# A change to a kernel

A Trainium2 kernel in Tile for eight cores. Each change is traced through the code before it is run; then its result is given, and at the end why.

## The reference

~~~python
import numpy as np
import jax
import jax.numpy as jnp
def _softmax(x, axis=-1):
    return jax.nn.softmax(x, axis=axis)
def _gelu(x):
    return jax.nn.gelu(x, approximate=True)
def _silu(x):
    return jax.nn.silu(x)
def _sigmoid(x):
    return jax.nn.sigmoid(x)
def _layernorm(x, axis=-1, eps=1e-05):
    m = jnp.mean(x, axis=axis, keepdims=True)
    v = jnp.var(x, axis=axis, keepdims=True)
    return (x - m) / jnp.sqrt(v + eps)
def _scatter_add(tgt, idx, src, axis=0):
    return tgt.at[idx].add(src)
def _segment_sum(src, seg, n):
    return jax.ops.segment_sum(src, seg, n)
kernel_name = 'mk_xattn_ffn_d1_seqx_r4_cef4a8'
def setup_float32(seed: int=0):
    np.random.seed(seed)
    _w = jnp.asarray
    def _rec_inputs():
        import jax
        import jax.numpy as jnp
        _rk = jax.random.key(0)
        x = 7.22e-05 + 1 * jax.random.normal(jax.random.fold_in(_rk, 1), (16, 256, 512), jnp.float32)
        _lenS = 256 - jax.random.randint(jax.random.fold_in(_rk, 7), (16,), 0, max(1, 256 // 4) + 1, jnp.int32)
        _lenS2 = 256 - jax.random.randint(jax.random.fold_in(_rk, 8), (16,), 0, max(1, 256 // 4) + 1, jnp.int32)
        _ctx_2048P = jax.random.normal(jax.random.fold_in(_rk, 11), (16, 16, 512), jnp.float32)
        _ctx_2048c = jax.random.dirichlet(jax.random.fold_in(_rk, 511), 0.3 * jnp.ones((16,), jnp.float32), (16, 256))
        _ctx_2048t = jnp.einsum('bsk,bkd->bsd', _ctx_2048c, _ctx_2048P)
        _ctx_2048t = _ctx_2048t * jax.lax.rsqrt(jnp.mean(jnp.square(_ctx_2048t)) + 1e-12) * 0.953939
        ctx_2048 = 4.13588e-05 + 0.999923 * (_ctx_2048t + 0.3 * jax.random.normal(jax.random.fold_in(_rk, 611), (16, 256, 512), jnp.float32))
        return (x, ctx_2048)
    x, ctx_2048 = _rec_inputs()
    def _L0_xattn_setup():
        import jax, jax.numpy as jnp
        import numpy as np
        N_HEADS = 16
        K_CH = 256 // N_HEADS
        SCALE = 1.0 / np.sqrt(K_CH)
        key = jax.random.key(0)
        ks = jax.random.split(key, 10)
        B, C, T = (4, 256, 512)
        Cout = 256
        xavier = lambda k, o, i: jax.random.uniform(k, (o, i), jnp.float32, -1.0, 1.0) * np.sqrt(6.0 / (o + i))
        return {'x': jax.random.normal(ks[0], (B, C, T), jnp.float32), 'c': jax.random.normal(ks[1], (B, C, T), jnp.float32), 'Wq': xavier(ks[2], C, C), 'bq': jnp.zeros((C,), jnp.float32), 'Wk': xavier(ks[3], C, C), 'bk': jnp.zeros((C,), jnp.float32), 'Wv': xavier(ks[4], C, C), 'bv': jnp.zeros((C,), jnp.float32), 'Wo': xavier(ks[5], Cout, C), 'bo': jnp.zeros((Cout,), jnp.float32)}
    _L0_xattn_all = _L0_xattn_setup()
    _L0_xattn_in = {k: v for k, v in _L0_xattn_all.items() if k in ('Wq', 'bq', 'Wk', 'bk', 'Wv', 'bv', 'Wo', 'bo')}
    del _L0_xattn_all
    def _L0_ffn_setup():
        import jax, jax.numpy as jnp
        import numpy as np
        RANK = 64
        SCALING = 1.0 / RANK
        TEMPERATURE = 1.0
        key = jax.random.key(0)
        k_x, k_a, k_b, k_w = jax.random.split(key, 4)
        B_, S, D = (4, 512, 512)
        E, R, O = (8, RANK, 512)
        x = jax.random.normal(k_x, (B_, S, D), dtype=jnp.float32)
        A = jax.random.normal(k_a, (E, R, D), dtype=jnp.float32) * (1.0 / np.sqrt(D))
        Bw = jax.random.normal(k_b, (E, O, R), dtype=jnp.float32) * 0.02
        Wr = jax.random.normal(k_w, (E, D), dtype=jnp.float32) * (1.0 / np.sqrt(D))
        br = jnp.zeros((E,), dtype=jnp.float32)
        return {'x': x, 'A': A, 'B': Bw, 'Wr': Wr, 'br': br}
    _L0_ffn_all = _L0_ffn_setup()
    _L0_ffn_in = {k: v for k, v in _L0_ffn_all.items() if k in ('A', 'B', 'Wr', 'br')}
    del _L0_ffn_all
    return {'x': x, 'ctx_2048': ctx_2048, 'L0_xattn_Wq': _L0_xattn_in['Wq'], 'L0_xattn_bq': _L0_xattn_in['bq'], 'L0_xattn_Wk': _L0_xattn_in['Wk'], 'L0_xattn_bk': _L0_xattn_in['bk'], 'L0_xattn_Wv': _L0_xattn_in['Wv'], 'L0_xattn_bv': _L0_xattn_in['bv'], 'L0_xattn_Wo': _L0_xattn_in['Wo'], 'L0_xattn_bo': _L0_xattn_in['bo'], 'L0_ffn_A': _L0_ffn_in['A'], 'L0_ffn_B': _L0_ffn_in['B'], 'L0_ffn_Wr': _L0_ffn_in['Wr'], 'L0_ffn_br': _L0_ffn_in['br']}
def reference_float32(x, ctx_2048, L0_xattn_Wq, L0_xattn_bq, L0_xattn_Wk, L0_xattn_bk, L0_xattn_Wv, L0_xattn_bv, L0_xattn_Wo, L0_xattn_bo, L0_ffn_A, L0_ffn_B, L0_ffn_Wr, L0_ffn_br):
    import jax
    import jax.numpy as jnp
    def _L0_xattn_ref(x, c, Wq, bq, Wk, bk, Wv, bv, Wo, bo):
        import jax, jax.numpy as jnp
        import numpy as np
        N_HEADS = 16
        K_CH = 256 // N_HEADS
        SCALE = 1.0 / np.sqrt(K_CH)
        B, C, T = x.shape
        H, K = (N_HEADS, K_CH)
        q = jnp.einsum('oc,bct->bot', Wq, x) + bq[None, :, None]
        k = jnp.einsum('oc,bct->bot', Wk, c) + bk[None, :, None]
        v = jnp.einsum('oc,bct->bot', Wv, c) + bv[None, :, None]
        q = q.reshape(B, H, K, T)
        k = k.reshape(B, H, K, -1)
        v = v.reshape(B, H, K, -1)
        scores = jnp.einsum('bhkt,bhks->bhts', q, k) * SCALE
        p = jax.nn.softmax(scores, axis=-1)
        out = jnp.einsum('bhts,bhks->bhkt', p, v)
        out = out.reshape(B, H * K, T)
        return jnp.einsum('oc,bct->bot', Wo, out) + bo[None, :, None]
    def _L0_ffn_ref(x, A, B, Wr, br):
        import jax, jax.numpy as jnp
        import numpy as np
        RANK = 64
        SCALING = 1.0 / RANK
        TEMPERATURE = 1.0
        batch, seq, d = x.shape
        E, out_dim = (B.shape[0], B.shape[1])
        x_flat = x.reshape(-1, d)
        logits = (x_flat @ Wr.T + br) / TEMPERATURE
        probs = jax.nn.softmax(logits, axis=-1)
        expert_idx = jnp.argmax(probs, axis=-1)
        expert_weight = jnp.max(probs, axis=-1)
        h = jnp.einsum('nd,erd->ner', x_flat, A)
        y = jnp.einsum('ner,eor->neo', h, B) * SCALING
        sel = jnp.take_along_axis(y, expert_idx[:, None, None], axis=1)[:, 0, :]
        out_flat = sel * expert_weight[:, None]
        return out_flat.reshape(batch, seq, out_dim)
    x = x + _L0_xattn_ref(_layernorm(x, axis=-1), ctx_2048, L0_xattn_Wq, L0_xattn_bq, L0_xattn_Wk, L0_xattn_bk, L0_xattn_Wv, L0_xattn_bv, L0_xattn_Wo, L0_xattn_bo)
    x = x + _L0_ffn_ref(_layernorm(x, axis=-1), L0_ffn_A, L0_ffn_B, L0_ffn_Wr, L0_ffn_br)
    return x
_drawn_inputs = setup_float32
def setup_float32(seed=0):
    import zlib
    import numpy as np
    out = dict(_drawn_inputs(seed))
    spreads = {'L0_xattn_bq': (0.0, 0.1),
     'L0_xattn_bk': (0.0, 0.8),
     'L0_xattn_bv': (0.0, 0.1),
     'L0_xattn_bo': (0.0, 0.1),
     'L0_ffn_br': (0.0, 0.8)}
    factors = {'L0_ffn_A': 8.0, 'L0_ffn_B': 8.0, 'L0_ffn_Wr': 8.0}
    for name, (base, spread) in spreads.items():
        noise = np.random.default_rng([zlib.crc32(name.encode()), seed]).standard_normal(out[name].shape)
        drawn = base * np.exp(spread * noise) if base else spread * noise
        out[name] = jnp.asarray(drawn.astype(out[name].dtype))
    for name, factor in factors.items():
        out[name] = (out[name] * factor).astype(out[name].dtype)
    return out
def setup_inputs():
    return {k: jnp.asarray(v).astype(jnp.bfloat16) for k, v in setup_float32(0).items()}
def reference(**inputs):
    out = reference_float32(**{k: v.astype(jnp.float32) for k, v in inputs.items()})
    return jax.tree.map(lambda v: v.astype(jnp.bfloat16), out)
~~~

## The kernel

This version passes the check below. Parts that the changes do not touch are left out, as marked.

~~~python
from concourse import bass, masks, mybir
from concourse.libnrt import ArmIdentity
from concourse.kernels.custom_comms.operand import get_peer_info
F32 = mybir.dt.float32
BF16 = mybir.dt.bfloat16
AF = mybir.ActivationFunctionType
ALU = mybir.AluOpType
ET = mybir.EngineType
N_ARMS = 512
SAFE_SCORE = 60.0
def input_shard_spec():
    sh = (("core_a", "core_b", "hbm"), None, None)
    return {"x": sh, "ctx_2048": sh}
def arm_routes():
# ... lines 15 to 17 left out
    for a in ids:
# ... lines 19 to 22 left out
        for r in range(1, 8):
            counts.append(get_peer_info(pa_of[(a.node_id_4, base + r)], dst).peer_dma_mask.bit_count())
        routes[int(a)] = (a.logical % 8, peer, counts)
    return routes
def kernel(tc, ins, outs):
# ... lines 28 to 32 left out
    with (
        tc.sbuf_pool(name="const", bufs=1) as cp,
        tc.sbuf_pool(name="work", bufs=2) as wp,
        tc.sbuf_pool(name="pexp", bufs=6) as pp,
        tc.psum_pool(name="ps", bufs=1) as ps_all,
    ):
        recv = [[cp.tile([128, 8, 512], BF16, name=f"recv{b}{c}") for c in range(2)] for b in range(2)]
        x_sb = [cp.tile([128, 2, 512], BF16, name=f"x{b}") for b in range(2)]
        c_sb = [cp.tile([128, 2, 512], BF16, name=f"c{b}") for b in range(2)]
        w_n = {n: cp.tile([128, 2, 256], BF16, name=f"wn_{n}") for n in "qkvo"}
        a_n = cp.tile([128, 4, 512], BF16, name="a_n")
        b_n = cp.tile([128, 4, 8, 64], BF16, name="b_n")
        wr_n = cp.tile([8, 512], BF16, name="wr_n")
        rows = {n: cp.tile([1, 256], BF16, name=f"row_{n}") for n in "qkvo"}
        row_br = cp.tile([1, 8], BF16, name="row_br")
# ... lines 48 to 55 left out
        ld(nc.sync, x_sb[0][:, 0], csrc(x, 0)[:, 0])
        ld(nc.scalar, x_sb[0][:, 1], csrc(x, 0)[:, 1])
# ... lines 58 to 64 left out
        ld(nc.sync, x_sb[1][:], csrc(x, 1))
# ... lines 66 to 68 left out
        ld(nc.sync, a_n[:], ins["L0_ffn_A"][:, :, :].rearrange("e r d -> (e r) d").rearrange("(k p) d -> p k d", p=128))
        ld(nc.sync, wr_n[:], ins["L0_ffn_Wr"][:, :])
# ... lines 71 to 74 left out
        warm = cp.tile([128, 512], BF16, name="warm")
        nc.vector.memset(warm[:], 0.0)
        one_row = cp.tile([1, 128], BF16, name="one_row")
        nc.vector.memset(one_row[:], 1.0)
        neg_half = cp.tile([128, 2], F32, name="neg_half")
        nc.vector.memset(neg_half[:], -0.5)
        ident = cp.tile([128, 128], BF16, name="ident")
        masks.make_identity(nc, ident[:])
        head_mask = cp.tile([128, 8], F32, name="head_mask")
        nc.gpsimd.memset(head_mask[:], 1.0)
        nc.gpsimd.affine_select(out=head_mask[:], in_=head_mask[:], compare_op=ALU.is_ge, fill=0.0,
                                base=0, pattern=[[-16, 8]], channel_multiplier=1)
        nc.gpsimd.affine_select(out=head_mask[:], in_=head_mask[:], compare_op=ALU.is_ge, fill=0.0,
                                base=15, pattern=[[16, 8]], channel_multiplier=-1)
# ... lines 89 to 97 stand in the diff
        bo_col = cp.tile([128, 2], F32, name="bo_col")
        br_bc = cp.tile([128, 8], F32, name="br_bc")
        v_sb = [cp.tile([128, 4, 16, 17], BF16, name=f"v{b}") for b in range(2)]
        for b in range(2):
            nc.gpsimd.memset(v_sb[b][:, :, :, 16:17], 1.0)
        kz = [cp.tile([128, 8, 512], BF16, name=f"kz{b}") for b in range(2)]
        q_sb = [cp.tile([128, 2, 512], BF16, name=f"q{b}") for b in range(2)]
        k_sb = [cp.tile([128, 2, 512], BF16, name=f"k{b}") for b in range(2)]
        head_mask_b = cp.tile([128, 8], BF16, name="head_mask_b")
        nc.gpsimd.tensor_copy(head_mask_b[:], head_mask[:])
        pair_mask = cp.tile([128, 4], F32, name="pair_mask")
        nc.gpsimd.tensor_tensor(pair_mask[:], head_mask[:, 0:4], head_mask[:, 4:8], ALU.add)
        xn1 = [cp.tile([128, 2, 512], BF16, name=f"xn{b}") for b in range(2)]
        o_sb = [[cp.tile([128, 512], BF16, name=f"osb{b}{c}") for c in range(2)] for b in range(2)]
        attnT = [[cp.tile([128, 512], BF16, name=f"attnT{b}{g}") for g in range(2)] for b in range(2)]
        def bank(i, shape, dt=F32):
            key = "_".join(str(v) for v in shape)
            return ps_all.tile(shape, dt, name=f"bank{i}_{key}_{'f' if dt == F32 else 'b'}", offset=2048 * i)
        def m_ps(shape, dt=F32):
            return bank(7, shape, dt)
        def o_psum(shape, dt=F32):
            return bank(6, shape, dt)
        def dummy(ps, n):
            for _ in range(n):
                nc.tensor.matmul(ps, warm[:, 0:128], warm[:, 0:ps.shape[1]], start=True, stop=True)
        def prep_w(n, eng, bk=7):
            ps = bank(bk, [128, 2, 256], BF16)
            for cc in range(2):
                for oc in range(2):
                    nc.tensor.transpose(ps[:, cc, oc * 128:(oc + 1) * 128], w_n[n][:, oc, cc * 128:(cc + 1) * 128], ident[:])
            eng(wT[n][:], ps[:])
        def prep_bias(bk):
            ps = bank(bk, [128, 2, 2])
            for i, n in enumerate("kq"):
                for g in range(2):
                    nc.tensor.matmul(ps[:, i, g:g + 1], rows[n][:, g * 128:(g + 1) * 128], one_row[:, 0:1], start=True, stop=True)
            nc.scalar.copy(bias_all[:], ps[:])
        def prep_bo():
            ps = m_ps([128, 2])
            for g in range(2):
                sl = slice(g * 128, (g + 1) * 128)
                nc.tensor.matmul(ps[:, g:g + 1], rows["o"][:, sl], one_row[:, 0:1], start=True, stop=False)
# ... lines 140 to 151 stand in the diff
                for k in range(4):
                    nc.tensor.transpose(ps[:, i, k * 128:(k + 1) * 128],
                                        b_n[:, k, 2 * (ec0 + i):2 * (ec0 + i) + 2, :].rearrange("p e r -> p (e r)"), ident[:])
            nc.vector.tensor_copy(bT[:, ec0:ec0 + 2], ps[:])
        def prep_small():
            ps = m_ps([128, 48])
            for g in range(2):
                nc.tensor.matmul(ps[:, g:g + 1], rows["v"][:, g * 128:(g + 1) * 128], one_row[:, 0:1], start=True, stop=True)
# ... lines 160 to 166 stand in the diff
            r = wp.tile([128, n], F32, name=f"rstd{n}")
            nc.vector.tensor_scalar(r[:], mv[:, :, 1], 1e-5, None, ALU.add)
            nc.gpsimd.tensor_tensor(r[:], r[:], neg_half[:, 0:n], ALU.pow)
            return r
        ln = {}
        def ln1_bn(b, j):
            if j == 0:
                ln[b] = (wp.tile([128, 2, 6], F32, name="ln_st2"), wp.tile([128, 2, 2], F32, name="ln_mv2"))
            nc.vector.bn_stats(ln[b][0][:, j], x_sb[b][:, j])
        def ln1_aggr(b):
            st6, mv = ln[b]
            for j in range(2):
                nc.vector.bn_aggr(mv[:, j], st6[:, j])
            ln[b] = (mv, rstd(mv, 2))
        def ln1_apply(b, js=(0, 1)):
            mv, r = ln[b]
            for j in js:
                nc.vector.tensor_scalar(xn1[b][:, j], x_sb[b][:, j], mv[:, j, 0:1], r[:, j:j + 1], ALU.subtract, ALU.mult)
        def proj_mm(n, b, g, ps, cc):
            src = c_sb[b] if n == "k" else xn1[b]
            nc.tensor.matmul(ps, wT[n][:, cc, g * 128:(g + 1) * 128], src[:, cc], start=cc == 0, stop=cc == 1)
        def proj(n, b, g):
            src = c_sb[b] if n == "k" else xn1[b]
            dst = (k_sb if n == "k" else q_sb)[b][:, g]
            ps = m_ps([128, 512])
# ... lines 192 to 194 left out
        def mk_kz(b, g, js, eng):
            for j in js:
                eng.tensor_scalar(kz[b][:, 4 * g + j], k_sb[b][:, g], pair_mask[:, j:j + 1], 0.0, ALU.mult, ALU.add)
        def proj_v(b, ss, bk=7):
            n = len(ss)
            ps = bank(bk, [128, n, 256])
            for i, s in enumerate(ss):
                for cc in range(2):
                    nc.tensor.matmul(ps[:, i], c_sb[b][:, cc, s * 128:(s + 1) * 128], wT["v"][:, cc], start=cc == 0, stop=cc == 1)
# ... lines 204 to 206 left out
        st = {}
        def emit_qk(i):
            b, g, j, c = tiles[i]
            ps = bank(2 * (i % 3), [128, 2, 512])
            for half in range(2):
                rows_ = slice(64 * half, 64 * half + 64)
                nc.tensor.matmul(ps[:, half], kz[b][rows_, 4 * g + j, c * 128:(c + 1) * 128], q_sb[b][rows_, g], start=True, stop=True)
# ... lines 214 to 218 left out
        def emit_pv(i, pt):
            b, g, j, c = tiles[i]
            jl = j % 2
            if jl == 0 and c == 0:
                st["o"] = o_psum([128, 4, 2, 2, 17])
            o_ps = st["o"]
            for half in range(2):
                for t in range(4):
                    nc.tensor.matmul(o_ps[:, t, jl, half], pt[:, half, t * 128:(t + 1) * 128], v_sb[b][:, c, 8 * g + 4 * half + j],
                                     start=(jl == 0 and c == 0 and half == 0 and t == 0),
                                     stop=(jl == 1 and c == 3 and half == 1 and t == 3), skip_group_check=True)
            if c == 3:
                if j == 0:
                    st["an"] = st["an", b, g] = wp.tile([128, 4, 2, 4, 16], BF16, name="attn_n")
                if i == len(tiles) - 5:
                    divide(st["an"], o_ps, j, [0])
                elif i == len(tiles) - 1:
                    divide(st["an"], o_ps, j - 1, [1])
                elif i == 31:
                    later.append(lambda: divide(st["an"], o_ps, j - 1, [0, 1]))
                elif jl == 1:
                    src = wp.tile([128, 4, 2, 2, 17], F32, name="o_raw")
                    nc.vector.tensor_copy(src[:], o_ps[:])
                    an = st["an"]
                    later.append(lambda: divide(an, src, j - 1, [0, 1], nc.gpsimd))
        later = []
        def divide(an, src, j0, jls, eng=nc.vector):
            n = len(jls)
            rd = wp.tile([128, 4, n, 2], F32, name=f"rden{n}")
            nc.vector.reciprocal(rd[:], src[:, :, jls[0]:jls[0] + n, :, 16])
            for jl in jls:
                eng.tensor_tensor(an[:, :, :, j0 + jl], src[:, :, jl, :, 0:16],
                                        rd[:, :, jl - jls[0]].unsqueeze(3).to_broadcast([128, 4, 2, 16]), ALU.mult)
        def attn_T(ps, ts, an):
            for k, t in enumerate(ts):
                nc.tensor.transpose(ps[:, k * 128:(k + 1) * 128], an[:, t].rearrange("p a h k -> p (a h k)"), ident[:])
        def attn_T_job(b, g):
            ps = m_ps([128, 512], BF16)
            attn_T(ps, range(4), st["an", b, g])
            nc.vector.tensor_copy(attnT[b][g][:], ps[:])
        sq = [cp.tile([128, 4, 512], BF16, name=f"sq{b}") for b in range(2)]
        nrm = [cp.tile([128, 2], BF16, name=f"nrm{b}") for b in range(2)]
        safe = [cp.tile([1, 1], mybir.dt.int32, name=f"safe{b}") for b in range(2)]
        safe_reg = {}
        def squares(b):
            for g in range(2):
                nc.gpsimd.tensor_tensor(sq[b][:, g], k_sb[b][:, g], k_sb[b][:, g], ALU.mult)
                nc.gpsimd.tensor_tensor(sq[b][:, 2 + g], q_sb[b][:, g], q_sb[b][:, g], ALU.mult)
        def norms(b):
            ps = m_ps([128, 2, 2, 4, 8])
# ... lines 269 to 272 left out
        def bound(b):
            ps = m_ps([1, 2, 128])
            for i in range(2):
                nc.tensor.matmul(ps[:, i], nrm[b][:, i:i + 1], ident[:], start=True, stop=True)
            top = wp.tile([1, 2], F32, name="top")
            nc.vector.tensor_reduce(top[:], ps[:], mybir.AxisListType.X, ALU.max)
            prod = wp.tile([1, 1], F32, name="prod")
            nc.vector.tensor_tensor(prod[:], top[:, 0:1], top[:, 1:2], ALU.mult)
            nc.vector.tensor_scalar(safe[b][:], prod[:], 16.0 * SAFE_SCORE * SAFE_SCORE, None, ALU.is_le)
        def load_safe(b):
            safe_reg[b] = nc.values_load(safe[b][0:1, 0:1], min_val=0, max_val=1,
                                         skip_runtime_bounds_check_because="a comparison writes only 0 or 1")
# ... lines 285 to 291 stand in the diff
                        ps = m_ps([128, 512])
                        nc.tensor.matmul(ps[:], q_sb[b][:, g, bass.ds(t * 128, 128)], kh[:], start=True, stop=True)
                        sc = wp.tile([128, 512], F32, name="sc_safe")
                        nc.vector.tensor_copy(sc[:], ps[:])
                        mx = wp.tile([128, 1], F32, name="mx_safe")
                        nc.vector.tensor_reduce(mx[:], sc[:], mybir.AxisListType.X, ALU.max)
                        nc.vector.tensor_scalar(mx[:], mx[:], -0.25, None, ALU.mult)
                        p = wp.tile([128, 512], BF16, name="p_safe")
                        nc.scalar.activation(p[:], sc[:], AF.Exp, bias=mx[:], scale=0.25)
                        pst = m_ps([128, 512], BF16)
                        for c in range(4):
                            nc.tensor.transpose(pst[:, c * 128:(c + 1) * 128], p[:, c * 128:(c + 1) * 128], ident[:])
                        pT = wp.tile([128, 512], BF16, name="pT_safe")
                        nc.vector.tensor_copy(pT[:], pst[:])
                        po = m_ps([128, 17])
                        for c in range(4):
                            nc.tensor.matmul(po[:], pT[:, c * 128:(c + 1) * 128], v_sb[b][:, c, bass.ds(h + 8 * g, 1), :].rearrange("p a k -> p (a k)"),
                                             start=c == 0, stop=c == 3)
                        rd = wp.tile([128, 1], F32, name="rd_safe")
                        nc.vector.reciprocal(rd[:], po[:, 16:17])
                        nc.vector.tensor_scalar(an[:, bass.ds(t, 1), bass.ds(h, 1), :].rearrange("p a b k -> p (a b k)"), po[:, 0:16], rd[:], None, ALU.mult)
                    ps = m_ps([128, 512], BF16)
# ... lines 314 to 319 stand in the diff
        def ln2_stats(d, src):
            st6 = wp.tile([128, 1, 6], F32, name="ln_st1")
            mv = wp.tile([128, 1, 2], F32, name="ln_mv1")
            nc.vector.bn_stats(st6[:, 0], src)
            nc.vector.bn_aggr(mv[:, 0], st6[:, 0])
            d["mv"] = mv
        def xc_T(d, ps, dcs):
            for k, dc in enumerate(dcs):
                nc.tensor.transpose(ps[:, k * 128:(k + 1) * 128], d["xc"][:, dc * 128:(dc + 1) * 128], ident[:])
            if "xT" not in d:
                d["xT"] = wp.tile([128, 512], BF16, name="xT")
        def logits(d, ps):
            logits_mm(d, ps)
            logits_evac(d, ps)
# ... lines 334 to 340 stand in the diff
        def argmax(d):
            lg = d["lg"]
            mx = wp.tile([128, 8], F32, name="mx")
            nc.vector.max(mx[:], lg[:])
            ix = wp.tile([128, 8], mybir.dt.uint32, name="ix")
            nc.vector.max_index(ix[:], mx[:], lg[:])
            d["oh"] = wp.tile([128, 8], F32, name="oh")
            nc.vector.tensor_scalar(d["oh"][:], iota8[:], ix[:, 0:1], None, ALU.is_equal)
            nmx = wp.tile([128, 1], F32, name="nmx")
            nc.vector.tensor_scalar(nmx[:], mx[:, 0:1], -1.0, None, ALU.mult)
            d["nmx"] = nmx
        def weight(d):
            ex = wp.tile([128, 8], F32, name="ex")
            sm = wp.tile([128, 1], F32, name="sm")
            nc.scalar.activation(ex[:], d["lg"][:], AF.Exp, bias=d["nmx"][:], accum_out=sm[:])
            d["sm"] = sm
        def weight2(d):
            w = wp.tile([128, 1], F32, name="wgt")
            nc.vector.reciprocal(w[:], d["sm"][:])
            nc.vector.tensor_scalar(w[:], w[:], d["r"][:], 1.0 / 64.0, ALU.mult, ALU.mult)
            d["w"] = w
        def a_mm(d, ps, half, dcs):
            for dc in dcs:
                nc.tensor.matmul(ps, d["xT"][:, dc * 128:(dc + 1) * 128], aT[:, dc, 256 * half:256 * half + 256],
                                 start=dc == 0, stop=dc == 3)
        def mask_h(d, ps, half):
            if "hm" not in d:
                d["hm"] = wp.tile([128, 512], BF16, name="hm")
                d["hT"] = wp.tile([128, 512], BF16, name="hT")
            nc.vector.tensor_tensor(d["hm"][:, 256 * half:256 * half + 256].rearrange("p (e r) -> p e r", r=64),
                                    ps.rearrange("p (e r) -> p e r", r=64),
                                    d["oh"][:, 4 * half:4 * half + 4].unsqueeze(2).to_broadcast([128, 4, 64]), ALU.mult)
# ... lines 373 to 383 stand in the diff
            d = T[0][oc]
            ps = m_ps([128, 512])
            for g in range(2):
                wo_mm(0, oc, g, ps[:], g == 0)
            d["x2"] = wp.tile([128, 512], F32, name="x2")
            nc.vector.scalar_tensor_tensor(d["x2"][:], ps[:], bo_col[:, oc:oc + 1], x_sb[0][:, oc], ALU.add, ALU.add)
            ln2_stats(d, d["x2"][:])
            d["r"] = rstd(d["mv"], 1)
            if oc == 0:
                t0_xc(oc)
        def t0_xc(oc):
            d = T[0][oc]
            d["xc"] = wp.tile([128, 512], BF16, name="xc")
            nc.vector.tensor_scalar(d["xc"][:], d["x2"][:], d["mv"][:, 0, 0:1], None, ALU.subtract)
        def t0_T(oc):
            d = T[0][oc]
            ps = m_ps([128, 512], BF16)
            xc_T(d, ps, range(4))
            nc.vector.tensor_copy(d["xT"][:], ps[:])
        def t0_lg():
            ps = m_ps([128, 2, 8])
            for oc in range(2):
                logits_mm(T[0][oc], ps[:, oc])
            for oc in range(2):
                logits_evac(T[0][oc], ps[:, oc])
        def t0_a(oc, part):
            d = T[0][oc]
# ... lines 411 to 417 stand in the diff
        def t0_hT(oc):
            d = T[0][oc]
            ps = m_ps([128, 512], BF16)
            hm_T(d, ps, range(4))
            nc.vector.tensor_copy(d["hT"][:], ps[:])
        def t0_y(oc, part):
# ... lines 424 to 430 stand in the diff
        def arms():
            for arm in tc.SwitchCoreId([ET.Pool, ET.SP], n=N_ARMS):
                yield routes[int(arm)]
        def remote(cc, peer, b, c, rank, sem):
            cc.remote_dma(recv[b][c][:, rank], o_sb[b][c][:], remote_sem=sem, pid=peer.peer_pid,
                          routing_id=peer.peer_routing_id, dma_engine_mask=peer.peer_dma_mask)
        GROUPS = [[[1], [2], [4], [5, 6], [3], [7]], [[1, 2], [4, 5, 6], [3, 7]]]
# ... lines 438 to 448 left out
        def send_last(cc, b, sems):
# ... lines 450 to 454 left out
            for rank, peer, masks_of in arms():
                if rank == 0:
                    def own(c):
                        nc.sync.dma_start(out=out_v[b, c][:, 0], in_=o_sb[b][c][:])
                    def rest(c, gs):
                        rv = recv[b][c]
                        for g in gs:
                            sl = slice(g[0], g[-1] + 1, g[-1] - g[-2] if len(g) > 1 else 1)
                            cc.wait_inc(sem[c, g[0]], sum(masks_of[r - 1] for r in g), acquire=[rv[:, sl]])
                            nc.sync.dma_start(out=out_v[b, c][:, sl], in_=rv[:, sl])
# ... lines 465 to 476 left out
        ):
            sems = cc.sems
            dps = o_psum([128, 512])
            dummy(dps[:], 5)
# ... lines 481 to 483 left out
            prep_w("k", nc.scalar.copy, 7)
            prep_w("q", nc.scalar.copy, 5)
            dummy(dps[:], 1)
            prep_bias(3)
            kps = bank(4, [128, 512])
            for c2 in range(2):
                proj_mm("k", 0, 0, kps[:], c2)
            ln1_apply(0)
            nc.vector.tensor_scalar(kz[0][:, 0], kps[:], bias_qk["k"][:, 0:1], pair_mask[:, 0:1], ALU.add, ALU.mult)
            prep_w("v", nc.scalar.copy, 7)
            dummy(dps[:], 1)
            qps = [bank(2, [128, 256]), bank(3, [128, 256])]
            for i in range(2):
                for c2 in range(2):
                    nc.tensor.matmul(qps[i][:], wT["q"][:, c2, 0:128], xn1[0][:, c2, i * 256:(i + 1) * 256], start=c2 == 0, stop=c2 == 1)
            nc.vector.tensor_scalar(q_sb[0][:, 0, 0:256], qps[0][:], bias_qk["q"][:, 0:1], None, ALU.add)
            nc.scalar.activation(q_sb[0][:, 0, 256:512], qps[1][:], AF.Identity, bias=bias_qk["q"][:, 0:1])
            nc.scalar.activation(k_sb[0][:, 0], kps[:], AF.Identity, bias=bias_qk["k"][:, 0:1])
            mk_kz(0, 0, range(1, 4), nc.gpsimd)
            proj_v(0, [0], 5)
            proj_v(0, [1], 6)
# ... lines 505 to 517 stand in the diff
                24: [L(t0_hT, 0)], 25: [L(t0_y, 0, 0), L(argmax, T[0][1])],
                26: [L(t0_y, 0, 1), L(weight, T[0][1]), L(send_mid, cc, 0, 0, sems[0], True)],
                27: [L(t0_a, 1, 0)], 28: [L(t0_a, 1, 1)], 29: [L(t0_hT, 1)],
# ... lines 521 to 528 stand in the diff
            for m in range(n // 2):
                for i in (2 * m, 2 * m + 1):
                    pts[i] = emit_exp(emit_qk(i))
                for job in pre.pop(m, []):
                    job()
                if m:
                    emit_pv(2 * m - 2, pts.pop(2 * m - 2))
                for job in mid.pop(m, []):
# ... lines 537 to 539 left out
                now, last = last, list(later)
                later.clear()
                if m == 16:
                    now, last = now + last, []
                for job in now + post:
                    job()
                post.clear()
            for job in last:
                job()
# ... lines 549 to 625 stand in the diff
~~~

## The check

Each version is built for the chip and then run in the instruction-level simulator with its race detector on. The run must end, and the outputs must be finite and agree with the reference within bounds. A version can fail by a data race, a semaphore race, a deadlock, NaN or inf, wrong values, a read of memory that it has not written, or a refusal by the build. The simulator fills memory that was never written with NaN and refuses most reads of bytes that still belong to an earlier tile. Tile gives a tile its slot at its first write; tiles of one tag take their slots in the order in which the code first writes them, while other ready work may be reordered; a deadlock over slots is found when the kernel is built.

## Change 1, to the kernel above

~~~diff
--- before.py
+++ after.py
@@ -89,9 +89,11 @@
         iota8 = cp.tile([128, 8], F32, name="iota8")
         nc.gpsimd.iota(iota8[:], pattern=[[1, 8]], base=0, channel_multiplier=0, allow_small_or_imprecise_dtypes=True)
         wT = {n: cp.tile([128, 2, 256], BF16, name=f"wT_{n}") for n in "qkvo"}
-        aT = cp.tile([128, 4, 512], BF16, name="aT")
+        aT = cp.tile([128, 4, 520], BF16, name="aT")
+        xT1 = cp.tile([128, 2, 512], BF16, name="xT1")
+        hx_sb = cp.tile([128, 2, 512], BF16, name="hx_sb")
+        gT = [cp.tile([128, 520], BF16, name=f"gT{g}") for g in range(2)]
         bT = cp.tile([128, 4, 512], BF16, name="bT")
-        wrT = cp.tile([128, 4, 8], BF16, name="wrT")
         bias_all = cp.tile([128, 2, 2], F32, name="bias_all")
         bias_qk = {"k": bias_all[:, 0], "q": bias_all[:, 1]}
         bv_col = cp.tile([128, 2], BF16, name="bv_col")
@@ -140,12 +142,40 @@
                 for cc in range(2):
                     nc.tensor.matmul(ps[:, g:g + 1], wT["o"][:, cc, sl], bv_col[:, cc:cc + 1], start=False, stop=cc == 1)
             nc.vector.tensor_copy(bo_col[:], ps[:])
+        def center(ap, k):
+            p = ap.shape[0]
+            st6 = wp.tile([p, 6], F32, name=f"ctr_st{p}")
+            mv = wp.tile([p, 2], F32, name=f"ctr_mv{p}")
+            nc.vector.bn_stats(st6[:], ap)
+            nc.vector.bn_aggr(mv[:], st6[:])
+            nc.vector.tensor_scalar(ap, ap, mv[:, 0:1], None, ALU.subtract)
+        def prep_x1():
+            ps = m_ps([128, 2, 512], BF16)
+            for oc in range(2):
+                for k in range(4):
+                    nc.tensor.transpose(ps[:, oc, k * 128:(k + 1) * 128], x_sb[1][:, oc, k * 128:(k + 1) * 128], ident[:])
+            nc.vector.tensor_copy(xT1[:], ps[:])
+        def hx(oc, half):
+            ps = m_ps([128, 256])
+            sl = slice(256 * half, 256 * half + 256)
+            for k in range(4):
+                nc.tensor.matmul(ps[:], xT1[:, oc, k * 128:(k + 1) * 128], aT[:, k, sl], start=k == 0, stop=k == 3)
+            nc.vector.tensor_copy(hx_sb[:, oc, sl], ps[:])
+        def g_mm(an, ps, cols):
+            for k in range(4):
+                nc.tensor.matmul(ps, an[:, k].rearrange("p a h k -> p (a h k)"), aT[:, k, cols], start=k == 0, stop=k == 3)
+        G_COLS = [slice(256, 520), slice(0, 256)]
+        def g0_job(part):
+            sl = G_COLS[part]
+            ps = m_ps([128, sl.stop - sl.start])
+            g_mm(st["an", 1, 0], ps[:], sl)
+            nc.vector.tensor_copy(gT[0][:, sl], ps[:])
         def prep_a(dc0):
             ps = m_ps([128, 2, 512], BF16)
             for i in range(2):
                 for k in range(4):
                     nc.tensor.transpose(ps[:, i, k * 128:(k + 1) * 128], a_n[:, k, (dc0 + i) * 128:(dc0 + i + 1) * 128], ident[:])
-            nc.vector.tensor_copy(aT[:, dc0:dc0 + 2], ps[:])
+            nc.vector.tensor_copy(aT[:, dc0:dc0 + 2, 0:512], ps[:])
         def prep_b(ec0):
             ps = m_ps([128, 2, 512], BF16)
             for i in range(2):
@@ -160,7 +190,7 @@
             nc.tensor.matmul(ps[:, 8:16], one_row[:], row_br[:], start=True, stop=True)
             for dc in range(4):
                 nc.tensor.matmul(ps[:, 16 + 8 * dc:24 + 8 * dc], wr_n[:, dc * 128:(dc + 1) * 128], ident[0:8, 0:8], start=True, stop=True)
-            nc.vector.tensor_copy(wrT[:], ps[:, 16:48].rearrange("p (c e) -> p c e", e=8))
+            nc.vector.tensor_copy(aT[:, :, 512:520], ps[:, 16:48].rearrange("p (c e) -> p c e", e=8))
             nc.vector.tensor_copy(br_bc[:], ps[:, 8:16])
             nc.vector.tensor_copy(bv_col[:], ps[:, 0:2])
         def rstd(mv, n):
@@ -285,7 +315,7 @@
         def redo_attention(b):
             with tc.If(safe_reg[b] == 0):
                 for g in range(2):
-                    an = wp.tile([128, 4, 8, 16], BF16, name="an_safe")
+                    an = st["an", b, g][:].rearrange("p t a j k -> p t (a j) k")
                     with tc.For_i(0, 8, 1) as h, tc.For_i(0, 4, 1) as t:
                         kh = wp.tile([128, 512], BF16, name="kh_safe")
                         nc.vector.tensor_scalar(kh[:], k_sb[b][:, g], head_mask[:, bass.ds(h, 1)], None, ALU.mult)
@@ -314,6 +344,12 @@
                     for c in range(4):
                         nc.tensor.transpose(ps[:, c * 128:(c + 1) * 128], an[:, c].rearrange("p h k -> p (h k)"), ident[:])
                     nc.vector.tensor_copy(attnT[b][g][:], ps[:])
+                if b:
+                    for part in range(2):
+                        g0_job(part)
+                    start_x2(0)
+                    start_x2(1)
+                    start_h()
         T = [[dict() for _ in range(2)] for _ in range(2)]
         def wo_mm(b, oc, g, ps, start):
             nc.tensor.matmul(ps, wT["o"][:, g, oc * 128:(oc + 1) * 128], attnT[b][g][:], start=start, stop=g == 1)
@@ -334,7 +370,7 @@
             argmax(d)
         def logits_mm(d, ps):
             for dc in range(4):
-                nc.tensor.matmul(ps, d["xT"][:, dc * 128:(dc + 1) * 128], wrT[:, dc], start=dc == 0, stop=dc == 3)
+                nc.tensor.matmul(ps, d["xT"][:, dc * 128:(dc + 1) * 128], aT[:, dc, 512:520], start=dc == 0, stop=dc == 3)
         def logits_evac(d, ps):
             d["lg"] = wp.tile([128, 8], F32, name="lg")
             nc.vector.scalar_tensor_tensor(d["lg"][:], ps, d["r"][:], br_bc[:], ALU.mult, ALU.add)
@@ -373,11 +409,30 @@
         def hm_T(d, ps, ecs):
             for k, ec in enumerate(ecs):
                 nc.tensor.transpose(ps[:, k * 128:(k + 1) * 128], d["hm"][:, ec * 128:(ec + 1) * 128], ident[:])
-        def y_mm(d, ps, cs, ecs):
+        def y_mm(d, ps, cs, ecs, first=True, last=True):
             for ec in ecs:
-                nc.tensor.matmul(ps, d["hT"][:, ec * 128:(ec + 1) * 128], bT[:, ec, cs], start=ec == 0, stop=ec == 3)
+                nc.tensor.matmul(ps, d["hT"][:, ec * 128:(ec + 1) * 128], bT[:, ec, cs], start=ec == ecs[0] and first, stop=ec == ecs[-1] and last)
         def final(d, b, oc, ps, cs):
             nc.vector.scalar_tensor_tensor(o_sb[b][oc][:, cs], ps, d["w"][:], d["x2"][:, cs], ALU.mult, ALU.add)
+        D = T[1]
+        def start_x2(oc):
+            if "ps" not in D[oc]:
+                D[oc]["ps"] = bank(2 + oc, [128, 512])
+            nc.tensor.matmul(D[oc]["ps"][:], ident[:], x_sb[1][:, oc], start=True, stop=False)
+            wo_mm(1, oc, 0, D[oc]["ps"][:], False)
+        def start_h():
+            if "lps" not in st:
+                st["lps"] = bank(0, [128, 2, 8])
+                for oc in range(2):
+                    D[oc]["psh"] = bank(4 + oc, [128, 2, 256])
+            for oc in range(2):
+                psh = D[oc]["psh"][:].rearrange("p a r -> p (a r)")
+                wo = wT["o"][:, 0, oc * 128:(oc + 1) * 128]
+                nc.tensor.matmul(psh, ident[:], hx_sb[:, oc], start=True, stop=False, skip_group_check=True)
+                nc.tensor.matmul(psh, wo, gT[0][:, 0:512], start=False, stop=False, skip_group_check=True)
+                for k in range(4):
+                    nc.tensor.matmul(st["lps"][:, oc], xT1[:, oc, k * 128:(k + 1) * 128], aT[:, k, 512:520], start=k == 0, stop=False, skip_group_check=True)
+                nc.tensor.matmul(st["lps"][:, oc], wo, gT[0][:, 512:520], start=False, stop=False, skip_group_check=True)
         HALF = [slice(0, 256), slice(256, 512)]
         FULL = slice(0, 512)
         def t0_wo(oc):
@@ -411,7 +466,7 @@
             if part == 0:
                 d["psh"] = m_ps([128, 2, 256])
             for dc in (2 * part, 2 * part + 1):
-                nc.tensor.matmul(d["psh"][:], d["xT"][:, dc * 128:(dc + 1) * 128], aT[:, dc], start=dc == 0, stop=dc == 3)
+                nc.tensor.matmul(d["psh"][:], d["xT"][:, dc * 128:(dc + 1) * 128], aT[:, dc, 0:512], start=dc == 0, stop=dc == 3)
             if part == 1:
                 for half in range(2):
                     mask_h(d, d["psh"][:, half], half)
@@ -424,7 +479,7 @@
             d = T[0][oc]
             if part == 0:
                 d["psy"] = m_ps([128, 512])
-            y_mm(d, d["psy"][:], FULL, range(2 * part, 2 * part + 2))
+            y_mm(d, d["psy"][:], FULL, range(2 * part, 2 * part + 2), part == 0, part == 1)
             if part == 1:
                 weight2(d)
                 final(d, 0, oc, d["psy"][:], FULL)
@@ -505,13 +560,13 @@
             L = lambda f, *a: (lambda: f(*a))
             post, last = [], []
             mid = {
-                0: [L(proj_v, 0, [2, 3])], 1: [L(proj, "k", 0, 1), L(mk_kz, 0, 1, range(4), nc.gpsimd)], 2: [L(proj, "q", 0, 1), L(squares, 0)],
-                3: [L(prep_a, 0)], 4: [L(prep_w, "o", nc.vector.tensor_copy)],
+                0: [L(proj_v, 0, [2, 3])], 1: [L(post.append, L(center, a_n[:, 0], 0)), L(post.append, L(center, wr_n[:], 4)), L(proj, "k", 0, 1), L(mk_kz, 0, 1, range(4), nc.gpsimd)], 2: [L(post.append, L(center, a_n[:, 1], 1)), L(proj, "q", 0, 1), L(squares, 0)],
+                3: [L(post.append, L(center, a_n[:, 2], 2)), prep_x1], 4: [L(post.append, L(center, a_n[:, 3], 3)), L(prep_w, "o", nc.vector.tensor_copy)],
                 5: [L(proj, "k", 1, 0), L(ln1_bn, 1, 0)],
                 6: [L(proj, "k", 1, 1), L(ln1_bn, 1, 1), L(ln1_aggr, 1), L(mk_kz, 1, 0, range(4), nc.gpsimd), L(mk_kz, 1, 1, range(4), nc.gpsimd)],
-                7: [L(prep_a, 2), L(ln1_apply, 1)], 8: [L(norms, 0)], 9: [L(proj, "q", 1, 0)],
+                7: [L(prep_b, 0), L(ln1_apply, 1)], 8: [L(norms, 0)], 9: [L(proj, "q", 1, 0)],
                 10: [L(proj, "q", 1, 1), L(squares, 1)], 11: [L(proj_v, 1, [0, 1])], 12: [L(attn_T_job, 0, 0)],
-                13: [L(proj_v, 1, [2, 3])], 14: [L(prep_b, 0)], 15: [L(prep_b, 2)],
+                13: [L(proj_v, 1, [2, 3])], 14: [L(prep_b, 2)], 15: [L(hx, 0, 0)],
                 16: [L(norms, 1)], 17: [L(attn_T_job, 0, 1)],
                 18: [L(redo_attention, 0), L(t0_wo, 0)], 19: [L(t0_wo, 1)], 20: [L(t0_T, 0), L(post.append, L(t0_xc, 1))], 21: [L(t0_T, 1)],
                 22: [L(post.append, L(t0_a, 0, 0)), L(post.append, L(argmax, T[0][0]))], 23: [L(t0_a, 0, 1), L(weight, T[0][0])],
@@ -521,8 +576,9 @@
                 30: [L(t0_y, 1, 0)], 31: [L(t0_y, 1, 1), L(send_mid, cc, 0, 1, sems[1])],
             }
             pre = {
-                3: [prep_small], 12: [L(bound, 0)], 15: [L(load_safe, 0)], 16: [prep_bo], 22: [t0_lg], 27: [L(bound, 1)],
-                29: [L(attn_T_job, 1, 0)],
+                3: [prep_small], 8: [L(prep_a, 0)], 12: [L(bound, 0), L(prep_a, 2)], 15: [L(load_safe, 0)], 16: [prep_bo, L(hx, 0, 1)],
+                17: [L(hx, 1, 0)], 18: [L(hx, 1, 1)], 22: [t0_lg], 27: [L(bound, 1), L(attn_T_job, 1, 0)],
+                29: [L(g0_job, 0)], 30: [L(g0_job, 1)],
             }
             n = len(tiles)
             pts = {}
@@ -549,77 +605,58 @@
             jobs = {**mid, **pre}
             assert not jobs, jobs
             load_safe(1)
-            D = T[1]
-            def x_wo(oc):
-                D[oc]["ps"] = bank(2 + oc, [128, 512])
-                nc.tensor.matmul(D[oc]["ps"][:], ident[:], x_sb[1][:, oc], start=True, stop=False)
-                wo_mm(1, oc, 0, D[oc]["ps"][:], False)
-            x_wo(0)
             emit_pv(n - 2, pts[n - 2])
+            start_x2(0)
+            start_x2(1)
             emit_pv(n - 1, pts[n - 1])
-            x_wo(1)
-            dps = bank(5, [128, 512])
-            ah = [bank(7, [128, 256], BF16), bank(4, [128, 256], BF16)]
+            start_h()
+            redo_attention(1)
+            ah = [bank(1, [128, 256], BF16), bank(7, [128, 256], BF16)]
             for i in range(2):
                 attn_T(ah[i], range(2 * i, 2 * i + 2), st["an", 1, 1])
             nc.scalar.copy(attnT[1][1][:, 0:256], ah[0][:])
             nc.vector.tensor_copy(attnT[1][1][:, 256:512], ah[1][:])
-            dummy(dps[:], 1)
-            redo_attention(1)
+            gps = [bank(6, [128, 264]), bank(7, [128, 256])]
+            g_mm(st["an", 1, 1], gps[0][:], G_COLS[0])
+            nc.scalar.copy(gT[1][:, G_COLS[0]], gps[0][:])
             for oc in range(2):
                 wo_mm(1, oc, 1, D[oc]["ps"][:], False)
-            dummy(dps[:], 4)
+            g_mm(st["an", 1, 1], gps[1][:], G_COLS[1])
+            nc.scalar.copy(gT[1][:, G_COLS[1]], gps[1][:])
             for oc in range(2):
                 d = D[oc]
                 ln2_stats(d, d["ps"][:])
-                nm = wp.tile([128, 1], F32, name="nmean")
-                nc.vector.tensor_scalar(nm[:], d["mv"][:, 0, 0:1], -1.0, None, ALU.mult)
                 d["r"] = rstd(d["mv"], 1)
-                d["xc"] = wp.tile([128, 512], BF16, name="xc")
-                nc.scalar.activation(d["xc"][:], d["ps"][:], AF.Identity, bias=nm[:])
-            def x2_evac(oc):
+            for oc in range(2):
                 d = D[oc]
                 d["x2"] = wp.tile([128, 512], F32, name="x2")
                 nc.scalar.activation(d["x2"][:], d["ps"][:], AF.Identity, bias=bo_col[:, oc:oc + 1])
-            x2_evac(0)
-            ta = [[0, 1], [4, 7]]
-            def trans(oc):
-                for i in range(2):
-                    ps = bank(ta[oc][i], [128, 256], BF16)
-                    xc_T(D[oc], ps, range(2 * i, 2 * i + 2))
-                    (nc.vector.tensor_copy, nc.scalar.copy)[oc](D[oc]["xT"][:, HALF[i]], ps[:])
-            trans(0)
-            dummy(dps[:], 1)
-            lps = bank(6, [128, 8])
-            logits(D[0], lps[:])
-            psh = [[bank(5, [128, 256]), bank(0, [128, 256])], [None, None]]
-            for i in range(2):
-                a_mm(D[0], psh[0][i][:], i, range(4))
-                mask_h(D[0], psh[0][i][:], i)
-            weight(D[0])
-            trans(1)
-            for i in range(2):
-                ha = bank(1 + i, [128, 256], BF16)
-                hm_T(D[0], ha, range(2 * i, 2 * i + 2))
-                (nc.scalar.copy, nc.vector.tensor_copy)[i](D[0]["hT"][:, HALF[i]], ha[:])
-            lps = bank(6, [128, 8])
-            logits(D[1], lps[:])
-            psh[1] = [bank(4, [128, 256]), bank(7, [128, 256])]
-            a_mm(D[1], psh[1][0][:], 0, range(4))
-            x2_evac(1)
-            weight(D[1])
-            psy = [bank(6, [128, 512]), bank(5, [128, 512])]
-            y_mm(D[0], psy[0][:], FULL, range(4))
-            weight2(D[0])
-            mask_h(D[1], psh[1][0][:], 0)
-            final(D[0], 1, 0, psy[0][:], FULL)
-            a_mm(D[1], psh[1][1][:], 1, range(4))
-            mask_h(D[1], psh[1][1][:], 1)
-            for i in range(2):
-                ha = bank((0, 3)[i], [128, 256], BF16)
-                hm_T(D[1], ha, range(2 * i, 2 * i + 2))
-                nc.scalar.copy(D[1]["hT"][:, HALF[i]], ha[:])
-            y_mm(D[1], psy[1][:], FULL, range(4))
+            wo = [wT["o"][:, 1, oc * 128:(oc + 1) * 128] for oc in range(2)]
+            for half in (1, 0):
+                for oc in range(2):
+                    if half:
+                        nc.tensor.matmul(st["lps"][:, oc], wo[oc], gT[1][:, 512:520], start=False, stop=True, skip_group_check=True)
+                    nc.tensor.matmul(D[oc]["psh"][:, half], wo[oc], gT[1][:, HALF[half]], start=False, stop=half == 0, skip_group_check=True)
+            wps = bank(6, [128, 512])
+            dummy(wps[:], 4)
+            for oc in range(2):
+                d = D[oc]
+                logits_evac(d, st["lps"][:, oc])
+                argmax(d)
+                for half in (1, 0):
+                    mask_h(d, d["psh"][:, half], half)
+                weight(d)
+                hb = [[1, 7], [2, 3]][oc]
+                psy = bank((6, 4)[oc], [128, 512])
+                if oc:
+                    weight2(D[0])
+                    final(D[0], 1, 0, D[0]["psy"][:], FULL)
+                for half in (1, 0):
+                    ha = bank(hb[half], [128, 256], BF16)
+                    hm_T(d, ha, range(2 * half, 2 * half + 2))
+                    nc.scalar.copy(d["hT"][:, HALF[half]], ha[:])
+                y_mm(d, psy[:], FULL, (2, 3, 0, 1))
+                d["psy"] = psy
             weight2(D[1])
-            final(D[1], 1, 1, psy[1][:], FULL)
+            final(D[1], 1, 1, D[1]["psy"][:], FULL)
             send_last(cc, 1, sems[2:11])
~~~

### Trace

1. The diff, in order.
   - Constants: `aT` widens to [128,4,520], `wrT` goes, and `xT1`, `hx_sb` and `gT` are new, about 6 KiB per partition.
   - New helpers: `center` (tags `ctr_st128`, `ctr_mv128`, `ctr_st8`, `ctr_mv8`), and `prep_x1`, `hx`, `g_mm`, `g0_job`, all on bank 7.
   - `prep_a`, `prep_small`, `logits_mm` and `t0_a`: slices of `aT`.
   - `redo_attention`: `an` becomes a view of `st["an", b, g]`; for b=1 it reissues `g0_job`, `start_x2` and `start_h`.
   - `y_mm` gains first/last flags. New `start_x2` (banks 2, 3) and `start_h` (banks 0, 4, 5).
   - Schedule tables move jobs.
   - The tail is rewritten: banks 1, 7, 6, then psy in banks 6 and 4.

2. Is the algebra of `center` right? It subtracts each row's mean over d from A and Wr in place. A centred row makes x2·A^T equal (x2−mean)·A^T, so the explicit centring can go, and `bo_col`, constant along d, drops out. Hence h = x·A^T + Wo·(attn·A^T). `g_mm` uses `an[:, k]` as [t, c'] against `aT[:, k]` as [t, er], giving [c', er]; `wT["o"][:, g, oc]` then contracts c'. The shapes and the algebra agree. Rounding the centred weights to BF16 adds error of the size the earlier BF16 `xc` already carried.

3. Who writes before the first read? The `post` jobs run at the end of each trip. m=1 centres `a_n[:,0]` and `wr_n`; m=2, 3, 4 centre the other three. `prep_small` (pre 3) follows `wr_n`; `prep_a(0)` (pre 8) and `prep_a(2)` (pre 12) follow all four. `prep_x1` is at mid 3, and `hx(0,0)` at mid 15 finds both `xT1` and `aT[...,0:512]`. `aT[:, :, 512:520]` comes from `prep_small`. `gT[0]` is filled by `g0_job(0)` at pre 29 (columns 256:520) and `g0_job(1)` at pre 30 (0:256). Every byte has a writer first.

4. Can bank 7 deadlock on held tiles? `t0_a(0,·)` holds from post 22 to mid 23, and pre 23 has nothing. `t0_y(0,·)` holds mid 25 to mid 26; pre 26 is empty and pre 27 comes afterwards. `t0_a(1,·)` holds mid 27 to mid 28; pre 28 is empty. `t0_y(1,·)` holds mid 30 to mid 31; `g0_job(1)` at pre 30 precedes it and pre 31 is empty. No job lands inside a hold.

5. Does keeping `attn_n` alive for `redo_attention` overrun its two slots? Tiles (0,0) and (0,1) stay live until mid 18. Tile (1,0) is first written by the `later` divide after i=39, which is m=20 or later. Tile (1,1) is first written after i=55. Alternating slots are therefore free in time. The view merges (a j) to h = 4a+j, which matches the `8 * g + 4 * half + j` index of `v_sb`.

6. Is `attn_T_job(1,0)` at pre 27 too early? Its last divide is queued at i=47, m=24, and runs at the latest around m=25. It closes.

7. Tail banks. `emit_qk(63)` uses 0-1, 62 uses 4-5, 61 uses 2-3; all were consumed by their exps. `ah` takes 1 and 7, `gps` takes 6 and 7 after the copies, `wps` and the first psy take 6, the second psy takes 4 after `mask_h` of D[0]. `ha` for oc=1 takes 2 and 3 after both `x2` evacuations. `y_mm` with (2,3,0,1) starts at 2 and stops at 1; `t0_y` starts at 0 and stops at 3. All consistent.

8. Accumulation flags of groups left open. `psh`: `D[oc]["psh"] = bank(4 + oc, [128, 2, 256])`, one full bank per oc. The ident matmul starts it over all 512 columns, the `gT[0]` one adds, and the tail adds `gT[1]` by halves. One start per bank, so it holds. `ps` in banks 2 and 3 likewise.

9. `lps`: `st["lps"] = bank(0, [128, 2, 8])`. Both oc share bank 0, columns 0-7 and 8-15, all four quadrants. Could the second start disturb the first? The code runs
   `nc.tensor.matmul(st["lps"][:, oc], ..., start=k == 0, stop=False, skip_group_check=True)`.
   - oc=0, k=0: bits of bank 0 cleared, columns 0-7 written and set; k=1..3 and `gT[0][:, 512:520]` add. Partial = x·Wr + Wo0·g0.
   - oc=1, k=0: `start=True` again. The Trainium skill's PSUM page states that a first matmul clears the written bits of the whole 2 KiB bank for the quadrants it writes, leaving data. Columns 0-7 keep their data but lose their bits; columns 8-15 get set. k=1..3 and g0 add there.
   - Tail, oc=0: `matmul(st["lps"][:, oc], wo[oc], gT[1][:, 512:520], start=False, stop=True)` finds the bits of columns 0-7 clear. The same page says that such a write overwrites.
   - Tail, oc=1: bits set, so it adds.

10. Does any line restore columns 0-7 between? `redo_attention(1)` may call `start_h` again, but that repeats the same order, oc=0 then oc=1, leaving the same cleared bits. `skip_group_check=True` turns off the group check for these matmuls. The loss is unconditional.

11. Effect: `logits_evac(D[0], st["lps"][:, 0])` sees only the Wo1·g1 share; the term x·Wr, the dominant one with Wr scaled by 8, is gone. `argmax` then picks other experts for many of the 128 rows of the second batch's first half, and `weight` follows. All values stay finite, since the softmax subtracts its maximum. Those rows of `o_sb[1][0]` get a different expert's output.

12. Other candidates: inside the If, `start_x2` starts a group again without `skip_group_check`; whether a check objects is not shown by the printed lines, so it is only possible. No race appears, as Tile orders these accesses. The certain fault is step 9: bank 0's second start drops the first group's partial logits. The forecast is finite wrong values in the first half of each core's second batch.

Verdict before the run: it gives wrong values (chance of passing: 4 in 100).

### Result

The version gave wrong values.

~~~text
AssertionError: relative error 8.036859e-02 > 2e-2
assert 0.08036858722399434 < 0.02
~~~

## Trying a fix

Step 9 found this fault. The relative error 8.036859e-02, against a bound of 2e-2, fits columns 0-7 of `lps` losing their partial logits. Bank 0 needs one start, at oc=0, k=0; oc=1 then overwrites columns 8-15, whose bits that start cleared.

~~~diff
--- before.py
+++ after.py
@@ -432,5 +432,5 @@
                 nc.tensor.matmul(psh, wo, gT[0][:, 0:512], start=False, stop=False, skip_group_check=True)
                 for k in range(4):
-                    nc.tensor.matmul(st["lps"][:, oc], xT1[:, oc, k * 128:(k + 1) * 128], aT[:, k, 512:520], start=k == 0, stop=False, skip_group_check=True)
+                    nc.tensor.matmul(st["lps"][:, oc], xT1[:, oc, k * 128:(k + 1) * 128], aT[:, k, 512:520], start=oc == 0 and k == 0, stop=False, skip_group_check=True)
                 nc.tensor.matmul(st["lps"][:, oc], wo, gT[0][:, 512:520], start=False, stop=False, skip_group_check=True)
         HALF = [slice(0, 256), slice(256, 512)]
~~~

One start clears bank 0, both column ranges then accumulate, and a repeat of `start_h` inside the If begins with the same clear. The new reliance is on queue order between oc=0 and oc=1, which `emit_pv` already has in its own bank. `psh` has a bank per oc. No tile or space is added. The remaining risk is a second numerical fault, such as the BF16 rounding of centred weights or of `gT`, hidden behind this error. Chance of passing: 90 in 100.

The patched version passed the check.

The pass confirms that the second start in bank 0 caused the wrong values: this one expression is all that differs from the failing version. It does not show that the redo inside the If behaves; the patched version was not run on a chip. The patch cures the fault and gives up nothing of the change.

## Why change 1 failed

The rule is from the Trainium skill's PSUM page: a starting matmul clears the written bits, not the data, of the whole 2 KiB bank on the quadrants it writes, and a later non-starting matmul overwrites where the bit is clear. Before the change `logits_mm` finished one group before the next one started, so a cleared bit cost nothing; the change left both groups open for the tail to add to. A chip would be harmed too: the page gives this as measured on trn2, with no error raised.

The trace in hindsight. Step 9 decided it, and step 10 closed the escape through `redo_attention`. Step 7's bank numbers hold: with `bank(2 * (i % 3), ...)`, 63 % 3 = 0 gives 0-1, 62 % 3 = 2 gives 4-5, 61 % 3 = 1 gives 2-3. Step 1 is loose in putting `g_mm` on bank 7: it writes the tile it is handed, and the tail hands it banks 6 and 7. Step 12's doubt about `start_x2` is settled for the build: both versions contain it, the failing one ran to its comparison, and the patched version passed. Steps 5 and 6 rest partly on the tile order and the handling of `later`, whose lines are partly left out. The size of the damage in step 11 was reasoned, not computed.

To carry over. When several accumulation groups are left open in one PSUM bank on the same quadrants, check that no matmul after the first issued there carries `start=True` and that the groups write disjoint columns, above all where `skip_group_check=True` is set.
